# A change to a kernel

A Trainium2 kernel in Tile for eight cores. Each change is traced through the code before it is run; then its result is given, and at the end why.

## The inputs

From the reference program:

~~~python
kernel_name = 'mk_cond_seq_d2_seqx_r8_a4cafb'
~~~

The reference program's inputs, by name, type and shape, before any split over the cores:

~~~text
x: bfloat16 [16, 128, 128]
cond_1024: bfloat16 [16, 128]
L0_cond_W_ada: bfloat16 [128, 768]
L0_cond_b_ada: bfloat16 [768]
L0_cond_Wq: bfloat16 [128, 128]
L0_cond_bq: bfloat16 [128]
L0_cond_Wk: bfloat16 [128, 128]
L0_cond_bk: bfloat16 [128]
L0_cond_Wv: bfloat16 [128, 128]
L0_cond_bv: bfloat16 [128]
L0_cond_Wo: bfloat16 [128, 128]
L0_cond_bo: bfloat16 [128]
L0_cond_W1: bfloat16 [128, 512]
L0_cond_b1: bfloat16 [512]
L0_cond_W2: bfloat16 [512, 128]
L0_cond_b2: bfloat16 [128]
L1_cond_W_ada: bfloat16 [128, 128]
L1_cond_b_ada: bfloat16 [128]
L1_cond_ln1_g: bfloat16 [128]
L1_cond_ln1_b: bfloat16 [128]
L1_cond_Wqkv: bfloat16 [3072, 128]
L1_cond_qn_g: bfloat16 [64]
L1_cond_qn_b: bfloat16 [64]
L1_cond_kn_g: bfloat16 [64]
L1_cond_kn_b: bfloat16 [64]
L1_cond_Wout: bfloat16 [128, 1024]
L1_cond_mlp_g: bfloat16 [128]
L1_cond_mlp_b: bfloat16 [128]
L1_cond_Wgate: bfloat16 [8, 128]
L1_cond_fc1s: bfloat16 [8, 512, 128]
L1_cond_b1s: bfloat16 [8, 512]
L1_cond_fc2s: bfloat16 [8, 128, 512]
L1_cond_b2s: bfloat16 [8, 128]
~~~

## The kernel

This version passes the check below.

~~~python
import math
import numpy as np
import concourse.bass as bass
from concourse import mybir
dt = mybir.dt
F32, F32R, BF, F16 = dt.float32, dt.float32r, dt.bfloat16, dt.float16
AF = mybir.ActivationFunctionType
OP = mybir.AluOpType
AX = mybir.AxisListType
EPS = 1e-5
NPASS = 4
def input_shard_spec():
    m = ("core_a", "core_b", "hbm")
    return {"x": (m, None, None), "cond_1024": (m, None)}
CB = []
def consts():
    import ml_dtypes
    p = np.arange(128)
    idm = np.eye(128, dtype=np.float32)
    blk = (p[:, None] // 64 == p[None, :] // 64).astype(np.float32) / 64
    ns0 = np.zeros((128, 4), np.float32)
    ns1 = np.zeros((128, 8), np.float32)
    for c in range(4):
        ns0[32 * np.arange(4) + 24 + c, c] = -1
    for c in range(8):
        ns1[64 * np.arange(2) + c, c] = -1
    e0 = (p[:, None] == 0).astype(np.float32)
    b2 = (p[:, None] // 64 == np.arange(2)[None, :]).astype(np.float32) / 64
    parts = [idm, idm - blk, np.ones((128, 128), np.float32), ns0, ns1, e0, b2]
    CB.clear()
    o = 0
    for q in parts:
        CB.append((o, o + q.shape[1]))
        o += q.shape[1]
    parts.append(np.zeros((128, o % 2), np.float32))
    f = np.stack([-((p % 32 >= 16) & (p % 32 < 24)).astype(np.float32), -((p % 32 >= 8) & (p % 32 < 16)).astype(np.float32), p + 1.0, 0 * p], 1)
    return np.concatenate(parts, 1).astype(ml_dtypes.bfloat16), f.astype(np.float32)
def selconst():
    import ml_dtypes
    s = np.zeros((32, 16, 128), np.float32)
    for c in range(16):
        for t in range(2):
            s[2 * c + t, c, 64 * t:64 * t + 64] = 1
    return s.astype(ml_dtypes.bfloat16)
def bc(ap, dim, n):
    a = ap.unsqueeze(dim)
    shape = list(a.shape)
    shape[dim] = n
    return a.broadcast_to(shape)
def kernel(tc, ins, outs):
    nc = tc.nc
    V, S, G, T = nc.vector, nc.scalar, nc.gpsimd, nc.tensor
    L0 = lambda k: ins["L0_cond_" + k]
    L1 = lambda k: ins["L1_cond_" + k]
    RG = [list(range(8))]
    with tc.sbuf_pool(name="c", bufs=1) as cp, tc.sbuf_pool(name="w", bufs=2) as wp, tc.psum_pool(name="ps", bufs=1) as pp:
        def sb(shape, dtype, name):
            return cp.tile(shape, dtype, name=name)
        wz = sb([128, 512], BF, "wz")
        V.memset(wz[:].bitcast(dt.uint32), 0)
        def ps(b, dtype=F32):
            return pp.tile([128, 512 if dtype == F32 else 1024], dtype, name="ps%d" % b, tag="ps%d" % b, bufs=3 if b < 2 else 2)
        def row(h):
            return h[:].unsqueeze(0)
        def mm(out, lhsT, rhs, st, sp):
            T.matmul(out, lhsT, rhs, start=st, stop=sp)
        x = sb([128, 2, 128], BF, "x")
        nc.sync.dma_start(out=x[:], in_=ins["x"].rearrange("b n d -> n b d"))
        wada = sb([128, 768], BF, "wada")
        rowsA = sb([8, 128], BF, "rowsA")
        nc.scalar.dma_start(out=rowsA[0:2, :], in_=ins["cond_1024"][:, :])
        nc.scalar.dma_start(out=wada[:], in_=L0("W_ada")[:, :])
        nc.scalar.dma_start(out=rowsA[2:8, :], in_=L0("b_ada")[:].rearrange("(r d) -> r d", d=128))
        S.preload_act_table_set("natural_log_exp_and_others")
        ci, cf = consts()
        cbt = sb([128, ci.shape[1]], BF, "cbt")
        nc.sync.dma_start(out=cbt[:], in_=nc.inline_tensor(ci, name="constb")[:, :])
        cft = sb([128, cf.shape[1]], F32, "cft")
        wqkvo = sb([128, 4, 128], BF, "wqkvo")
        for i, k in enumerate(("Wq", "Wk", "Wv", "Wo")):
            nc.sync.dma_start(out=wqkvo[:, i, :], in_=L0(k)[:, :])
            if i == 1:
                nc.sync.dma_start(out=cft[:], in_=nc.inline_tensor(cf, name="constf")[:, :])
        epsc = sb([128, 1], F32, "epsc")
        G.memset(epsc[:], EPS)
        mhalf = sb([128, 1], F32, "mhalf")
        G.memset(mhalf[:], -0.5)
        brow = sb([128, 1280], BF, "brow")
        G.memset(brow[:].bitcast(dt.uint32), 0)
        off = {}
        o = 0
        for k, h, n in (("bq", L0("bq"), 128), ("bv", L0("bv"), 128), ("b_ada", L0("b_ada"), 768), ("bo", L0("bo"), 128), ("b2", L0("b2"), 128)):
            off[k] = o
            G.dma_start(out=brow[0:1, o:o + n], in_=row(h))
            o += n
        w1 = sb([128, 512], BF, "w1")
        nc.sync.dma_start(out=w1[:], in_=L0("W1")[:, :])
        w2 = sb([128, 4, 128], BF, "w2")
        nc.sync.dma_start(out=w2[:], in_=L0("W2").rearrange("(c p) d -> p c d", p=128))
        wpad = sb([128, 2, 16, 32], BF, "wpad")
        G.memset(wpad[:].rearrange("p a h e -> p (a h e)").bitcast(dt.uint32), 0)
        bqpad = sb([128, 16, 32], BF, "bqpad")
        G.memset(bqpad[:].rearrange("p h e -> p (h e)").bitcast(dt.uint32), 0)
        rowsB = sb([128, 128], BF, "rowsB")
        G.memset(rowsB[:].bitcast(dt.uint32), 0)
        cB = {}
        r = 0
        cB["b1"] = r
        G.dma_start(out=rowsB[r:r + 4, :], in_=L0("b1")[:].rearrange("(r d) -> r d", d=128))
        r += 4
        wqkv = sb([128, 16, 128], BF, "wqkv")
        for g in range(2):
            nc.sync.dma_start(out=wqkv[:, 8 * g:8 * g + 8, :], in_=L1("Wqkv")[1024 * g:1024 * g + 1024, :].rearrange("(c p) d -> p c d", p=128))
        for k, h in (("lb_ada", L1("b_ada")), ("ln1_g", L1("ln1_g")), ("ln1_b", L1("ln1_b")), ("mlp_g", L1("mlp_g")), ("mlp_b", L1("mlp_b"))):
            cB[k] = r
            nc.sync.dma_start(out=rowsB[r:r + 1, :], in_=row(h))
            r += 1
        for k in ("qn_b", "kn_g"):
            cB[k] = r
            nc.sync.dma_start(out=rowsB[r:r + 1, :].rearrange("r (t d) -> r t d", t=2), in_=bc(row(L1(k)), 1, 2))
            r += 1
        cB["wg"] = r
        nc.sync.dma_start(out=rowsB[r:r + 8, :], in_=L1("Wgate")[:, :])
        r += 8
        cB["b1s"] = r
        nc.sync.dma_start(out=rowsB[r:r + 32, :], in_=L1("b1s").rearrange("e (c d) -> (e c) d", d=128))
        r += 32
        grow = sb([128, 2, 64], BF, "grow")
        V.memset(grow[:].rearrange("p a d -> p (a d)").bitcast(dt.uint32), 0)
        nc.sync.dma_start(out=grow[0:1, 0, :], in_=row(L1("qn_g")))
        nc.sync.dma_start(out=grow[0:1, 1, :], in_=row(L1("kn_g")))
        sel = sb([128, 16, 128], BF, "sel")
        G.memset(sel[:].rearrange("p c d -> p (c d)").bitcast(dt.uint32), 0)
        nc.sync.dma_start(out=sel[0:32, :, :], in_=nc.inline_tensor(selconst(), name="constsel")[:, :, :])
        wada1 = sb([128, 128], BF, "wada1")
        nc.sync.dma_start(out=wada1[:], in_=L1("W_ada")[:, :])
        browS = sb([128, 1024], BF, "browS")
        wvT = sb([128, 1, 1024], BF, "wvT")
        nc.sync.dma_start_transpose(out=wvT[:], in_=L1("Wqkv")[2048:3072, :])
        woT = sb([128, 8, 128], BF, "woT")
        nc.sync.dma_start_transpose(out=woT[:], in_=L1("Wout")[:, :])
        fc1T = sb([128, 1, 4096], BF, "fc1T")
        nc.sync.dma_start_transpose(out=fc1T[:], in_=L1("fc1s").rearrange("e h d -> (e h) d"))
        fc2T = sb([128, 4, 1024], BF, "fc2T")
        nc.sync.dma_start_transpose(out=fc2T[:], in_=L1("fc2s").rearrange("e d h -> (e d) h"))
        idb, cen, onesb, nsel0, nsel1, e0c, blk2 = (cbt[:, o0:o1] for o0, o1 in CB)
        mq, mkk, t128 = (cft[:, i:i + 1] for i in range(3))
        id32 = sb([128, 128], F32, "id32")
        V.tensor_copy(id32[:], idb)
        id16 = sb([128, 128], F16, "id16")
        V.tensor_copy(id16[:], idb)
        e0b = e0c.broadcast_to([128, 128])
        def ln_stats(src, pool=False):
            st = wp.tile([128, 6], F32, name="st")
            ag = wp.tile([128, 2], F32, name="ag")
            rs = wp.tile([128, 1], F32, name="rs")
            V.bn_stats(st[:], src)
            V.bn_aggr(ag[:], st[:])
            if pool:
                G.tensor_scalar(rs[:], ag[:, 1:2], EPS, None, OP.add)
                G.tensor_tensor(rs[:], rs[:], mhalf[:], OP.pow)
            else:
                S.activation(rs[:], ag[:, 1:2], AF.Ln, bias=epsc[:])
                S.activation(rs[:], rs[:], AF.Exp, scale=-0.5)
            return ag, rs
        def ln_apply(src, dst, s):
            V.tensor_scalar(dst, src, s[0][:, 0:1], s[1][:], OP.subtract, OP.mult)
        def mod_hilo(b, src, scale, shift, name, act):
            p = ps(b)
            T.transpose(p[:, 0:128], src, id32[:])
            h32 = wp.tile([128, 128], F32, name="h32")
            hi = sb([128, 128], F16, name + "hi%d" % b)
            lo = sb([128, 128], F16, name + "lo%d" % b)
            if act:
                S.activation(h32[:], p[:, 0:128], AF.Identity, bias=shift, scale=scale)
            else:
                V.tensor_scalar(h32[:], p[:, 0:128], scale, shift, OP.mult, OP.add)
            V.tensor_copy(hi[:], h32[:])
            V.tensor_tensor(lo[:], h32[:], hi[:], OP.subtract)
            return hi, lo
        ET = mybir.EngineType
        man = tc.manual_schedule(engines={ET.PE, ET.Activation, ET.DVE, ET.Pool})
        man.__enter__()
        def adv(gen, label):
            while next(gen) != label:
                pass
        def warm(n, b=2):
            p = ps(b)
            for i in range(n):
                mm(p[:], wz[:, 0:128], wz[:], True, True)
        warm(7)
        pA = ps(2, BF)
        T.transpose(pA[:, 0:8], rowsA[:], idb[0:8, 0:8])
        colA = sb([128, 8], F32, "colA")
        cT = sb([128, 2], BF, "cT")
        ln0 = [sb([128, 128], F32, "ln0%d" % b) for b in range(2)]
        ln_apply(x[:, 0, :], ln0[0][:], ln_stats(x[:, 0, :]))
        V.tensor_copy(colA[:], pA[:, 0:8])
        V.tensor_copy(cT[:], colA[:, 0:2])
        ln_apply(x[:, 1, :], ln0[1][:], ln_stats(x[:, 1, :]))
        warm(2)
        pada = ps(2)
        for i, ch in enumerate((0, 1, 3, 4)):
            mm(pada[:, 2 * i:2 * i + 2], wada[:, ch * 128:(ch + 1) * 128], cT[:], True, True)
        ada = sb([128, 4, 2], F32, "ada")
        for i, ch in enumerate((0, 1, 3, 4)):
            V.tensor_scalar(ada[:, i, :], pada[:, 2 * i:2 * i + 2], colA[:, 2 + ch:3 + ch], float(i % 2), OP.add, OP.add)
        th = sb([128, 2], F32, "th")
        S.activation(th[:], colA[:, 0:2], AF.Exp, scale=-1.0)
        for i in range(2):
            V.tensor_copy(wpad[:, i, :, 0:24].rearrange("p h (r e) -> p h r e", r=3),
                          bc(wqkvo[:, i, :].rearrange("p (h e) -> p h e", h=16), 2, 3))
        vhi, vlo = sb([128, 2, 16, 9], F16, "vhi"), sb([128, 2, 16, 9], F16, "vlo")
        G.memset(vhi[:], 1.0)
        G.memset(vlo[:], 0.0)
        mx0 = sb([128, 2, 128], BF, "mx0")
        G.memset(mx0[:].rearrange("p b n -> p (b n)").bitcast(dt.uint32), 0)
        selq = sb([128, 8, 128], F16, "selq")
        rTs = [sb([128, 128], F16, "rT%d" % b) for b in range(2)]
        mx1 = sb([128, 2, 128], BF, "mx1")
        sc0 = 1.0 / math.sqrt(8.0)
        x1 = sb([128, 2, 128], F32, "x1")
        x1b = sb([128, 2, 128], F32, "x1b")
        xb = sb([128, 2, 128], F32, "xb")
        wog = sb([128, 2, 128], F32, "wog")
        gate = sb([128, 2, 2, 128], F32, "gate")
        w2g = sb([128, 2, 4, 128], F32, "w2g")
        gb2 = sb([128, 2, 128], F32, "gb2")
        bob2 = sb([128, 2, 128], F32, "bob2")
        def gates():
            pg = ps(2)
            for gi, ch in enumerate((2, 5)):
                for b in range(2):
                    dst = pg[:, (gi * 2 + b) * 128:(gi * 2 + b + 1) * 128]
                    mm(dst, cT[:, b:b + 1].broadcast_to([128, 128]), wada[:, ch * 128:(ch + 1) * 128], True, False)
                    mm(dst, e0b, brow[:, off["b_ada"] + ch * 128:off["b_ada"] + (ch + 1) * 128], False, True)
            pb = ps(2)
            mm(pb[:, 0:256], e0b, brow[:, off["bo"]:off["bo"] + 256], True, True)
            S.copy(gate[:].rearrange("p a b d -> p (a b d)"), pg[:])
            S.copy(bob2[:].rearrange("p a d -> p (a d)"), pb[:, 0:256])
            for b in range(2):
                G.tensor_tensor(wog[:, b, :], wqkvo[:, 3, :], gate[:, 0, b, :], OP.mult)
                G.tensor_tensor(xb[:, b, :], bob2[:, 0, :], gate[:, 0, b, :], OP.mult)
                G.tensor_tensor(xb[:, b, :], xb[:, b, :], x[:, b, :], OP.add)
            for b in range(2):
                G.tensor_tensor(gb2[:, b, :], bob2[:, 1, :], gate[:, 1, b, :], OP.mult)
            for b in range(2):
                G.tensor_tensor(w2g[:, b, :, :], w2[:], bc(gate[:, 1, b, :], 1, 4), OP.mult)
        def attn0(b):
            hi, lo = mod_hilo(b, ln0[b][:], ada[:, 1, b:b + 1], ada[:, 0, b:b + 1], "h0", b == 1)
            yield "h"
            qk = []
            for i, mcol in ((0, mq), (1, mkk)):
                dst = sb([128, 4, 128], F16, "qk%d%d" % (i, b))
                t1 = sb([128, 4, 128], F16, "qkt%d%d" % (i, b))
                p = ps(b)
                for c in range(4):
                    w = wpad[:, i, 4 * c:4 * c + 4, :].rearrange("p h e -> p (h e)")
                    d = p[:, c * 128:(c + 1) * 128]
                    mm(d, w, hi[:], True, False)
                    mm(d, w, lo[:], False, i == 1)
                    if i == 0:
                        mm(d, bqpad[:, 4 * c:4 * c + 4, :].rearrange("p h e -> p (h e)"), e0b, False, True)
                t1v = t1[:].rearrange("p c n -> p (c n)")
                S.copy(t1v, p[:])
                yield "qk"[i] + "p"
                V.scalar_tensor_tensor(dst[:].rearrange("p c n -> p (c n)"), t1v, mcol, p[:], OP.mult, OP.add)
                qk.append(dst)
                yield "qk"[i]
            Qp, Kp = qk
            p = ps(2)
            mm(p[:, 0:128], hi[:], wqkvo[:, 2, :], True, False)
            mm(p[:, 0:128], lo[:], wqkvo[:, 2, :], False, False)
            mm(p[:, 0:128], e0b, brow[:, off["bv"]:off["bv"] + 128], False, True)
            yield "vm"
            pv = p[:, 0:128].rearrange("p (h e) -> p h e", h=16)
            S.copy(vhi[:, b, :, 0:8], pv)
            yield "vh"
            V.tensor_tensor(vlo[:, b, :, 0:8], pv, vhi[:, b, :, 0:8], OP.subtract)
            yield "v"
            PT = sb([128, 4, 4, 128], F16, "PT0%d" % b)
            rsl = [slice(32 * j, 32 * j + 32) for j in range(4)]
            sp = [ps(b), ps(b), ps(b), ps(2)]
            for c in range(4):
                for j in range(4):
                    mm(sp[j][:, c * 128:(c + 1) * 128], Qp[rsl[j], c, :], Kp[rsl[j], c, :], True, True)
            yield "s"
            for j in range(4):
                V.tensor_reduce(mx0[:, b, 32 * j + 24:32 * j + 28], sp[j][:].rearrange("p (c k) -> p c k", c=4), AX.X, OP.max)
                yield "m%d" % j
            pm = ps(b, BF)
            T.transpose(pm[:, 0:128], mx0[:, b, :], idb)
            mT = wp.tile([128, 128], BF, name="mT")
            if b == 0:
                S.copy(mT[:], pm[:, 0:128])
            else:
                V.tensor_copy(mT[:], pm[:, 0:128])
            yield "mT"
            sp = [ps(b), ps(b), ps(b), ps(2)]
            for _ in range(3 - 2 * b):
                mm(sp[0][:], wz[:, 0:128], wz[:], True, True)
            for c in range(4):
                for j in range(4):
                    mm(sp[j][:, c * 128:(c + 1) * 128], Kp[rsl[j], c, :], Qp[rsl[j], c, :], True, False)
                for j in range(4):
                    mm(sp[j][:, c * 128:(c + 1) * 128], nsel0[rsl[j], c:c + 1].broadcast_to([32, 128]), mT[rsl[j], :], False, True)
            yield "st"
            for j in range(4):
                S.activation(PT[:, j, :, :].rearrange("p c q -> p (c q)"), sp[j][:], AF.Exp, scale=sc0)
                yield "e%d" % j
            p = ps(b)
            for j in range(4):
                for c in range(4):
                    h = 4 * c + j
                    mm(p[:, h * 9:(h + 1) * 9], PT[:, j, c, :], vhi[:, b, h, :], True, False)
                    mm(p[:, h * 9:(h + 1) * 9], PT[:, j, c, :], vlo[:, b, h, :], False, True)
            pv = p[:, 0:144].rearrange("p (h e) -> p h e", h=16)
            rc = wp.tile([128, 16], F32, name="rc")
            V.reciprocal(rc[:], pv[:, :, 8])
            O0 = wp.tile([128, 128], F32, name="O0")
            V.tensor_tensor(O0[:].rearrange("p (h e) -> p h e", h=16), pv[:, :, 0:8], bc(rc[:], 2, 8), OP.mult)
            yield "o"
            p = ps(b)
            T.transpose(p[:, 0:128], O0[:], id32[:])
            OT0 = wp.tile([128, 128], F32, name="OT0")
            S.copy(OT0[:], p[:, 0:128])
            yield "t"
            p = ps(b)
            mm(p[:, 0:128], OT0[:], wog[:, b, :], True, True)
            V.tensor_tensor(x1[:, b, :], p[:, 0:128], xb[:, b, :], OP.add)
            yield "x"
        wT = sb([128, 16, 128], F16, "wT")
        def copy(eng, dst, src):
            (S.copy if eng is S else eng.tensor_copy)(dst, src)
        def prep_w_mm(g, b):
            p = ps(b)
            for i in range(4):
                mm(p[:, i * 128:(i + 1) * 128], wqkv[:, 4 * g + i, :], cen, True, True)
            return p
        def prep_w_ev(g, p):
            V.tensor_copy(wT[:, 4 * g:4 * g + 4, :].rearrange("p c n -> p (c n)"), p[:])
        a0, a1 = attn0(0), attn0(1)
        adv(a0, "h")
        warm(1)
        adv(a1, "h")
        warm(3)
        gates()
        G.memset(mx1[:].rearrange("p b n -> p (b n)").bitcast(dt.uint32), 0)
        G.memset(selq[:].rearrange("p c d -> p (c d)").bitcast(dt.uint32), 0)
        for r_ in rTs:
            G.memset(r_[:].bitcast(dt.uint32), 0)
        G.memset(browS[:].bitcast(dt.uint32), 0)
        nc.sync.dma_start(out=browS[0:1, :], in_=L1("b2s")[:, :].rearrange("e d -> (e d)").unsqueeze(0))
        warm(1)
        V.tensor_copy(bqpad[0:1, :, 0:24].rearrange("p h (r e) -> p h r e", r=3),
                      bc(brow[0:1, off["bq"]:off["bq"] + 128].rearrange("p (h e) -> p h e", h=16), 2, 3))
        adv(a0, "qp")
        adv(a0, "q")
        adv(a0, "k")
        adv(a0, "vh")
        adv(a1, "qp")
        adv(a0, "v")
        adv(a1, "q")
        adv(a0, "s")
        adv(a1, "kp")
        adv(a0, "m0")
        adv(a0, "m1")
        adv(a1, "k")
        adv(a1, "vh")
        warm(4, 1)
        adv(a0, "m2")
        adv(a1, "v")
        adv(a0, "m3")
        adv(a1, "s")
        adv(a0, "mT")
        adv(a0, "st")
        for j in range(4):
            adv(a0, "e%d" % j)
        pw0 = prep_w_mm(0, 0)
        for j in range(4):
            adv(a1, "m%d" % j)
        adv(a1, "mT")
        pB = ps(0)
        mm(pB[:, 0:128], rowsB[:], idb, True, True)
        mm(pB[:, 128:256], wada1[:], idb, True, True)
        mm(pB[:, 256:384], e0b, grow[:].rearrange("p a d -> p (a d)"), True, True)
        adv(a1, "st")
        prep_w_ev(0, pw0)
        gk = sb([32, 2, 64], F32, "gk")
        V.tensor_copy(gk[:].rearrange("p a d -> p (a d)"), pB[0:32, 256:384])
        gq = sb([32, 64], F32, "gq")
        V.scalar_tensor_tensor(gq[:], gk[:, 0, :], 0.125, gk[:, 1, :], OP.mult, OP.mult)
        G.tensor_tensor(selq[0:32, :, :].rearrange("p c (t d) -> p (c t) d", t=2), sel[0:32, 0:8, :].rearrange("p c (t d) -> p (c t) d", t=2), bc(gq[:], 1, 16), OP.mult)
        colB = sb([128, 128], F32, "colB")
        V.tensor_copy(colB[:], pB[:, 0:128])
        wada1T = sb([128, 128], F32, "wada1T")
        V.tensor_copy(wada1T[:], pB[:, 128:256])
        V.tensor_scalar(th[:], th[:], 1.0, None, OP.add)
        V.reciprocal(th[:], th[:])
        silu = sb([128, 2], F32, "silu")
        V.tensor_tensor(silu[:], th[:], colA[:, 0:2], OP.mult)
        cb = lambda k, i=0: colB[:, cB[k] + i:cB[k] + i + 1]
        qB = sb([128, 1], F32, "qB")
        V.tensor_scalar(qB[:], cb("qn_b"), cb("kn_g"), 0.125, OP.mult, OP.mult)
        adv(a0, "o")
        pw1 = prep_w_mm(1, 2)
        warm(4, 0)
        for j in range(4):
            adv(a1, "e%d" % j)
        adv(a0, "t")
        prep_w_ev(1, pw1)
        S.preload_act_table_set("gelu_and_others")
        pw = ps(2)
        mm(pw[:, 0:2], wada1T[:], silu[:], True, True)
        adv(a0, "x")
        lnf = [sb([128, 128], F32, "lnf%d" % b) for b in range(2)]
        s0 = ln_stats(x1[:, 0, :], True)
        G.tensor_tensor(x1b[:, 0, :], x1[:, 0, :], gb2[:, 0, :], OP.add)
        sh1 = sb([128, 2], F32, "sh1")
        V.tensor_scalar(sh1[:], pw[:, 0:2], cb("lb_ada"), cb("ln1_b"), OP.add, OP.add)
        adv(a1, "o")
        warm(4)
        ln_apply(x1[:, 0, :], lnf[0][:], s0)
        adv(a1, "t")
        warm(3)
        hl0 = mod_hilo(0, lnf[0][:], ada[:, 3, 0:1], ada[:, 2, 0:1], "h0b", False)
        adv(a1, "x")
        s1 = ln_stats(x1[:, 1, :], True)
        G.tensor_tensor(x1b[:, 1, :], x1[:, 1, :], gb2[:, 1, :], OP.add)
        x2 = sb([128, 2, 128], F32, "x2")
        def ffn1(b, hl):
            hi, lo = hl
            p = ps(b)
            mm(p[:].rearrange("p (c n) -> p c n", c=4), rowsB[:], bc(idb[:, cB["b1"]:cB["b1"] + 4], 2, 128), True, False)
            for c in range(4):
                d = p[:, c * 128:(c + 1) * 128]
                mm(d, w1[:, c * 128:(c + 1) * 128], hi[:], False, False)
                mm(d, w1[:, c * 128:(c + 1) * 128], lo[:], False, c == 3)
            y = sb([128, 4, 128], F32, "y0%d" % b)
            for c2 in range(2):
                S.activation(y[:, 2 * c2:2 * c2 + 2, :].rearrange("p c n -> p (c n)"), p[:, c2 * 256:(c2 + 1) * 256], AF.Gelu)
            return y
        def ffn2(b, y):
            p = ps(b)
            for c in range(4):
                mm(p[:, 0:128], y[:, c, :], w2g[:, b, c, :], c == 0, c == 3)
            V.tensor_tensor(x2[:, b, :], p[:, 0:128], x1b[:, b, :], OP.add)
        x3 = sb([128, 2, 128], F32, "x3")
        v1s, h1s = {}, {}
        def vproj(b):
            v1s[b] = sb([128, 1024], F16, "v1%d" % b)
            for g in range(2):
                p = ps(b)
                mm(p[:], h1s[b][:], wvT[:, 0, 512 * g:512 * g + 512], True, True)
                S.copy(v1s[b][:, g * 512:(g + 1) * 512], p[:])
        def attn1(b):
            ln = wp.tile([128, 128], F16, name="lnh")
            s = ln_stats(x2[:, b, :], b == 0)
            yield "ln"
            ln_apply(x2[:, b, :], ln[:], s)
            p = ps(b, F16)
            T.transpose(p[:, 0:128], ln[:], id16[:])
            h1 = sb([128, 128], F16, "h1%d" % b)
            V.tensor_scalar(h1[:], p[:, 0:128], cb("ln1_g"), sh1[:, b:b + 1], OP.mult, OP.add)
            h1s[b] = h1
            yield "h"
            raw = sb([128, 16, 128], F16, "raw%d" % b)
            qk = sb([128, 16, 128], F16, "qkn%d" % b)
            sq = sb([128, 16, 128], BF, "sq%d" % b)
            for u in range(4):
                p = ps(b)
                for i in range(4):
                    mm(p[:, i * 128:(i + 1) * 128], wT[:, 4 * u + i, :], h1[:], True, True)
                rw = raw[:, 4 * u:4 * u + 4, :].rearrange("p c n -> p (c n)")
                sqv = sq[:, 4 * u:4 * u + 4, :].rearrange("p c n -> p (c n)")
                S.copy(rw, p[:])
                if u == 0:
                    G.tensor_tensor(sqv, rw, rw, OP.mult)
                elif u == 3:
                    S.activation(sqv, p[:], AF.Square)
                else:
                    V.tensor_tensor(sqv, rw, rw, OP.mult)
                yield "u%d" % u
            pvv = ps(2)
            for c in (4, 5, 6, 7, 8, 9, 10, 11, 0, 1, 2, 3, 12, 13, 14, 15):
                mm(pvv[:, 2 * c:2 * c + 2], sq[:, c, :], blk2, True, True)
            lr = wp.tile([128, 32], F32, name="lr")
            S.activation(lr[:], pvv[:, 0:32], AF.Ln, bias=epsc[:])
            rr = wp.tile([128, 32], F16, name="rr")
            S.activation(rr[:], lr[:], AF.Exp, scale=-0.5)
            yield "rr"
            p = ps(2, F16)
            T.transpose(p[0:32, 0:128], rr[:], id16[:])
            rT = rTs[b]
            S.copy(rT[0:32, :], p[0:32, 0:128])
            yield "rT"
            def norm(u):
                p = ps(b)
                for i in range(4):
                    c = 4 * u + i
                    mm(p[:, i * 128:(i + 1) * 128], selq[:, c, :] if c < 8 else sel[:, c, :], rT[:], True, True)
                dst = qk[:, 4 * u:4 * u + 4, :].rearrange("p c n -> p (c n)")
                rw = raw[:, 4 * u:4 * u + 4, :].rearrange("p c n -> p (c n)")
                if u == 0:
                    V.tensor_tensor(dst, p[:], rw, OP.mult)
                else:
                    rb = wp.tile([128, 512], F16, name="rb")
                    S.copy(rb[:], p[:])
                    V.tensor_tensor(dst, rb[:], rw, OP.mult)
                if u < 2:
                    V.tensor_scalar(dst, dst, qB[:], None, OP.add)
            hs = [slice(0, 64), slice(64, 128)]
            def smax(g, hp):
                rs_ = slice(64 * hp, 64 * hp + 64)
                p = ps(b)
                for i in range(4):
                    c = 4 * g + i
                    mm(p[:, i * 128:(i + 1) * 128], qk[rs_, c, :], qk[rs_, 8 + c, :], True, True)
                V.tensor_reduce(mx1[:, b, 64 * hp + 4 * g:64 * hp + 4 * g + 4], p[:].rearrange("p (c k) -> p c k", c=4), AX.X, OP.max)
            norm(0)
            norm(2)
            yield "n0"
            norm(1)
            yield "n1"
            smax(0, 0)
            norm(3)
            yield "n2"
            smax(0, 1)
            smax(1, 0)
            yield "s2"
            smax(1, 1)
            yield "s3"
            pm = ps(b, BF)
            T.transpose(pm[:, 0:128], mx1[:, b, :], idb)
            mT = wp.tile([128, 128], BF, name="mT")
            S.copy(mT[:], pm[:, 0:128])
            yield "mT"
            PT = sb([128, 2, 8, 128], F16, "PT1%d" % b)
            On = sb([128, 8, 2, 64], F16, "On%d" % b)
            OT = sb([128, 8, 128], F16, "OT%d" % b)
            def st(g):
                sp = [ps(b), ps(b)]
                for i in range(4):
                    c = 4 * g + i
                    for hp in range(2):
                        mm(sp[hp][:, i * 128:(i + 1) * 128], qk[hs[hp], 8 + c, :], qk[hs[hp], c, :], True, False)
                    for hp in range(2):
                        mm(sp[hp][:, i * 128:(i + 1) * 128], nsel1[hs[hp], c:c + 1].broadcast_to([64, 128]), mT[hs[hp], :], False, True)
                for hp in range(2):
                    S.activation(PT[:, hp, 4 * g:4 * g + 4, :].rearrange("p c q -> p (c q)"), sp[hp][:], AF.Exp)
            def av(g):
                po = ps(b)
                pz = ps(2)
                for hp in range(2):
                    for i in range(4):
                        c = 4 * g + i
                        h = 2 * c + hp
                        mm(po[:, (2 * i + hp) * 64:(2 * i + hp + 1) * 64], PT[:, hp, c, :], v1s[b][:, h * 64:(h + 1) * 64], True, True)
                        mm(pz[:, 2 * i + hp:2 * i + hp + 1], PT[:, hp, c, :], onesb[:, 0:1], True, True)
                rz = wp.tile([128, 8], F32, name="rz")
                V.reciprocal(rz[:], pz[:, 0:8])
                V.tensor_tensor(On[:, 4 * g:4 * g + 4, :, :].rearrange("p c t d -> p (c t) d"), po[:].rearrange("p (h d) -> p h d", h=8), bc(rz[:], 2, 64), OP.mult)
            def tr(g):
                p = ps(b, F16)
                for i in range(4):
                    T.transpose(p[:, i * 128:(i + 1) * 128], On[:, 4 * g + i, :, :].rearrange("p t d -> p (t d)"), id16[:])
                (V.tensor_copy if b == 0 else S.copy)(OT[:, 4 * g:4 * g + 4, :].rearrange("p c n -> p (c n)"), p[:, 0:512])
            st(0)
            yield "st0"
            st(1)
            yield "st1"
            av(0)
            yield "av0"
            av(1)
            yield "av1"
            tr(0)
            yield "tr0"
            tr(1)
            yield "tr1"
            p = ps(b)
            for c in range(8):
                mm(p[:, 0:128], OT[:, c, :], woT[:, c, :], c == 0, c == 7)
            V.tensor_tensor(x3[:, b, :], p[:, 0:128], x2[:, b, :], OP.add)
            yield "x"
        y0 = ffn1(0, hl0)
        pw2 = prep_w_mm(2, 2)
        warm(2)
        ln_apply(x1[:, 1, :], lnf[1][:], s1)
        hl1 = mod_hilo(1, lnf[1][:], ada[:, 3, 1:2], ada[:, 2, 1:2], "h0b", False)
        prep_w_ev(2, pw2)
        ffn2(0, y0)
        b0, b1 = attn1(0), attn1(1)
        adv(b0, "ln")
        y1 = ffn1(1, hl1)
        S.preload_act_table_set("natural_log_exp_and_others")
        adv(b0, "h")
        pw3 = prep_w_mm(3, 2)
        prep_w_ev(3, pw3)
        ffn2(1, y1)
        adv(b0, "u0")
        adv(b1, "ln")
        adv(b0, "u1")
        warm(1)
        adv(b1, "h")
        adv(b0, "u2")
        adv(b0, "u3")
        adv(b1, "u0")
        warm(1)
        adv(b0, "rr")
        adv(b1, "u1")
        adv(b0, "rT")
        adv(b1, "u2")
        warm(1)
        adv(b1, "u3")
        adv(b0, "n0")
        warm(1)
        adv(b0, "n1")
        adv(b1, "rr")
        adv(b0, "n2")
        adv(b1, "rT")
        warm(1)
        adv(b0, "s2")
        adv(b1, "n0")
        warm(1)
        adv(b0, "s3")
        vproj(0)
        adv(b1, "n1")
        warm(1)
        adv(b0, "mT")
        adv(b1, "n2")
        vproj(1)
        adv(b0, "st0")
        adv(b1, "s2")
        adv(b0, "st1")
        adv(b1, "s3")
        warm(1)
        adv(b0, "av0")
        adv(b1, "mT")
        warm(1)
        adv(b1, "st0")
        adv(b0, "av1")
        adv(b0, "tr0")
        warm(1)
        adv(b1, "st1")
        adv(b0, "tr1")
        adv(b1, "av0")
        adv(b1, "av1")
        adv(b0, "x")
        adv(b1, "tr0")
        warm(1)
        adv(b1, "tr1")
        adv(b1, "x")
        man.__exit__(None, None, None)
        gT = sb([128, 256], BF, "gT")
        for b in range(2):
            ln = wp.tile([128, 128], BF, name="lnb")
            ln_apply(x3[:, b, :], ln[:], ln_stats(x3[:, b, :]))
            p = ps(b, BF)
            T.transpose(p[:, 0:128], ln[:], idb)
            V.tensor_scalar(gT[:, b * 128:(b + 1) * 128], p[:, 0:128], cb("mlp_g"), cb("mlp_b"), OP.mult, OP.add)
        pr = sb([128, 16], F32, "pr")
        pg = ps(2)
        gl = sb([128, 2, 8], F32, "gl")
        gm = sb([128, 2], F32, "gm")
        ge = sb([128, 2, 8], F32, "ge")
        gs = sb([128, 2], F32, "gs")
        for b in range(2):
            p = ps(b)
            T.transpose(p[:, 0:128], x3[:, b, :], id32[:])
            tT = wp.tile([128, 128], F32, name="tT")
            S.copy(tT[:], p[:, 0:128])
            mm(pg[:, b * 8:(b + 1) * 8], tT[:], colB[:, cB["wg"]:cB["wg"] + 8], True, True)
        pv = pg[:, 0:16].rearrange("p (b e) -> p b e", b=2)
        V.tensor_reduce(gm[:], pv, AX.X, OP.max)
        V.tensor_tensor(gl[:], pv, bc(gm[:], 2, 8), OP.subtract)
        gexp = S.activation(ge[:], gl[:], AF.Exp)
        V.tensor_reduce(gs[:], ge[:], AX.X, OP.add)
        gr = sb([128, 2], F32, "gr")
        V.reciprocal(gr[:], gs[:])
        V.tensor_tensor(pr[:].rearrange("p (e b) -> p b e", e=8), ge[:], bc(gr[:], 2, 8), OP.mult)
        with tc.issue_after(gexp.ins):
            S.preload_act_table_set("gelu_apprx_tanh_and_others")
        pex = sb([128, 16], F32, "pex")
        with tc.collective(replica_groups=RG, shared_outs=[pex[:]], sems=1) as cc:
            (recv,) = cc.sems
            inc = cc.remote_dma_broadcast_einops(pex[:].rearrange("p (r b) -> p r b", r=8), pr[:], remote_sem=recv, rearrange="R p (S b) -> S p R b")
            cc.wait_inc(recv, inc, acquire=[pex[:]])
        pv2 = sb([128, 2048], F32, "pv2")
        for g in (2, 0, 3, 1):
            p = ps(g % 2)
            for i in range(4):
                T.transpose(p[:, i * 128:(i + 1) * 128], pex[:, 4 * g + i:4 * g + i + 1].broadcast_to([128, 128]), id32[:])
            dst = pv2[:, g * 512:(g + 1) * 512]
            if g >= 2:
                S.copy(dst, p[:])
            else:
                V.tensor_copy(dst, p[:])
        lo_ = sb([128, NPASS + 1], F32, "lo_")
        V.memset(lo_[:, 0:1], 0.0)
        W = 1.0 + 1e-6
        junk = sb([128, 1024], BF, "junk")
        junk2 = sb([128, 1024], BF, "junk2")
        thr = wp.tile([128, 1], F32, name="thr")
        V.tensor_scalar(thr[:], t128, W / 129.0, None, OP.mult)
        for k in range(NPASS):
            step = W / 129.0
            ct = wp.tile([128, 1], F32, name="ct")
            sg = wp.tile([128, 1], F32, name="sg")
            S.activation(junk2[:], pv2[:, 1024:], AF.Sign, bias=thr[:], scale=-1.0, accum_out=sg[:])
            V.tensor_scalar(junk[:], pv2[:, 0:1024], thr[:], None, OP.is_ge, OP.add, accum_out=ct[:])
            need = wp.tile([128, 1], F32, name="need")
            G.tensor_scalar(need[:], sg[:], 0.5, -256.0, OP.mult, OP.add)
            base = wp.tile([128, 1], F32, name="base")
            if k < NPASS - 1:
                V.tensor_scalar(base[:], t128, step / 129.0, lo_[:, k:k + 1], OP.mult, OP.add)
            ind = wp.tile([128, 1], BF, name="ind")
            V.tensor_scalar(ind[:], ct[:], need[:], None, OP.is_ge)
            p = ps(2)
            mm(p[:, 0:1], onesb, ind[:], True, True)
            if k < NPASS - 1:
                thr = wp.tile([128, 1], F32, name="thr")
                V.tensor_scalar(thr[:], p[:, 0:1], step, base[:], OP.mult, OP.add)
            V.tensor_scalar(lo_[:, k + 1:k + 2], p[:, 0:1], step, lo_[:, k:k + 1], OP.mult, OP.add)
            W = step
        thx = sb([128, 8], F32, "thx")
        with tc.collective(replica_groups=RG, shared_outs=[thx[:]], sems=1) as cc:
            (recv,) = cc.sems
            inc = cc.remote_dma_broadcast_einops(thx[:], lo_[:, NPASS:NPASS + 1], remote_sem=recv, repeat="R p f -> S p (R f)")
            cc.wait_inc(recv, inc, acquire=[thx[:]])
        Ysb = [sb([128, 8, 128], F16, "Y%d" % b) for b in range(2)]
        for hf in range(2):
            Y = [ps(b) for b in range(2)]
            for b in range(2):
                mm(Y[b][:], e0b, browS[:, hf * 512:(hf + 1) * 512], True, False)
            for e in range(4 * hf, 4 * hf + 4):
                a = wp.tile([128, 4, 256], BF, name="a")
                for c2 in range(2):
                    p = ps(c2)
                    r0 = cB["b1s"] + 4 * e + 2 * c2
                    mm(p[:].rearrange("p (c n) -> p c n", c=2), rowsB[:], bc(idb[:, r0:r0 + 2], 2, 256), True, False)
                    for i in range(2):
                        mm(p[:, i * 256:(i + 1) * 256], fc1T[:, 0, (4 * e + 2 * c2 + i) * 128:(4 * e + 2 * c2 + i + 1) * 128], gT[:], False, i == 1)
                    S.activation(a[:, 2 * c2:2 * c2 + 2, :].rearrange("p c n -> p (c n)"), p[:], AF.Gelu_apprx_tanh)
                for b in range(2):
                    for c in range(4):
                        mm(Y[b][:, (e % 4) * 128:(e % 4 + 1) * 128], a[:, c, b * 128:(b + 1) * 128], fc2T[:, c, 128 * e:128 * e + 128], False, e % 4 == 3 and c == 3)
            for b in range(2):
                V.tensor_copy(Ysb[b][:, 4 * hf:4 * hf + 4, :].rearrange("p e d -> p (e d)"), Y[b][:])
        wgt = sb([128, 8, 2], F32, "wgt")
        wgh = sb([128, 2, 8], F16, "wgh")
        prv = pr[:].rearrange("p (e b) -> p e b", e=8)
        V.tensor_tensor(wgt[:], prv, bc(thx[:], 2, 2), OP.is_ge)
        V.tensor_tensor(wgh[:].rearrange("p b e -> p e b"), wgt[:], prv, OP.mult)
        mine = [sb([128, 128], BF, "mine%d" % b) for b in range(2)]
        every = [sb([128, 8, 128], BF, "every%d" % b) for b in range(2)]
        for b in range(2):
            yw = sb([128, 8, 128], F16, "yw%d" % b)
            V.tensor_tensor(yw[:], Ysb[b][:], bc(wgh[:, b, :], 2, 128), OP.mult)
            p = ps(b)
            for e in range(8):
                mm(p[:, 0:128], id16[:], yw[:, e, :], e == 0, e == 7)
            V.tensor_tensor(mine[b][:], p[:, 0:128], x3[:, b, :], OP.add)
        with tc.collective(replica_groups=RG, shared_outs=[every[0][:], every[1][:]], sems=2) as cc:
            inc = [cc.remote_dma_broadcast_einops(every[b][:], mine[b][:], remote_sem=cc.sems[b], repeat="R p f -> S p R f") for b in range(2)]
            for b in range(2):
                cc.wait_inc(cc.sems[b], inc[b], acquire=[every[b][:]])
        for b in range(2):
            nc.sync.dma_start(out=outs[0].rearrange("(r b) n d -> b n r d", r=8)[b], in_=every[b][:])
~~~

## The check

Each version is built for the chip and then run in the instruction-level simulator with its race detector on. The run must end, and the outputs must be finite and agree with the reference within bounds. A version can fail by a data race, a semaphore race, a deadlock, NaN or inf, wrong values, a read of memory that it has not written, or a refusal by the build. The simulator fills memory that was never written with NaN and refuses most reads of bytes that still belong to an earlier tile. Tile gives a tile its slot at its first write; tiles of one tag take their slots in the order in which the code first writes them, while other ready work may be reordered; a deadlock over slots is found when the kernel is built. The race detector takes semaphore waits and drains, with what follows from them, as order. Queue order serves between TensorE's matmuls and transposes, except in the row-tile case below; on another engine it does not order a compute instruction's write after an earlier compute instruction's read, whatever the distance. It also counts as data races, when nothing orders them, two engines on one PSUM bank and 32-partition quadrant, reads included; two matmuls from different row tiles of one tiling mode into one bank and quadrant; and two Pool instructions in which different Q7 cores both read or both write the same 16 partitions, the cores being counted from each operand's start partition. A wait on an engine's compute instruction covers its earlier compute instructions. Most reads of SBUF or PSUM bytes last written under another tensor's name are refused, padding included.

## Change 1, to the kernel above

~~~diff
--- before.py
+++ after.py
@@ -13,6 +13,7 @@
     m = ("core_a", "core_b", "hbm")
     return {"x": (m, None, None), "cond_1024": (m, None)}
 CB = []
+STEP = []
 def consts():
     import ml_dtypes
     p = np.arange(128)
@@ -42,6 +43,13 @@
         for t in range(2):
             s[2 * c + t, c, 64 * t:64 * t + 64] = 1
     return s.astype(ml_dtypes.bfloat16)
+def rowconst():
+    w, out = 1.0 + 1e-6, []
+    for k in range(NPASS):
+        w /= 129.0
+        STEP.append(w)
+        out.append((np.arange(128) + 1) * w)
+    return np.broadcast_to(np.concatenate(out)[None, :], (128, 128 * NPASS)).astype(np.float32).copy()
 def bc(ap, dim, n):
     a = ap.unsqueeze(dim)
     shape = list(a.shape)
@@ -132,6 +140,9 @@
         sel = sb([128, 16, 128], BF, "sel")
         G.memset(sel[:].rearrange("p c d -> p (c d)").bitcast(dt.uint32), 0)
         nc.sync.dma_start(out=sel[0:32, :, :], in_=nc.inline_tensor(selconst(), name="constsel")[:, :, :])
+        STEP.clear()
+        rows = sb([128, NPASS, 128], F32, "rows")
+        nc.sync.dma_start(out=rows[:].rearrange("p k t -> p (k t)"), in_=nc.inline_tensor(rowconst(), name="constrow")[:, :])
         wada1 = sb([128, 128], BF, "wada1")
         nc.sync.dma_start(out=wada1[:], in_=L1("W_ada")[:, :])
         browS = sb([128, 1024], BF, "browS")
@@ -645,121 +656,177 @@
         adv(b0, "tr1")
         adv(b1, "av0")
         adv(b1, "av1")
-        adv(b0, "x")
-        adv(b1, "tr0")
-        warm(1)
-        adv(b1, "tr1")
-        adv(b1, "x")
-        man.__exit__(None, None, None)
         gT = sb([128, 256], BF, "gT")
-        for b in range(2):
-            ln = wp.tile([128, 128], BF, name="lnb")
-            ln_apply(x3[:, b, :], ln[:], ln_stats(x3[:, b, :]))
-            p = ps(b, BF)
-            T.transpose(p[:, 0:128], ln[:], idb)
-            V.tensor_scalar(gT[:, b * 128:(b + 1) * 128], p[:, 0:128], cb("mlp_g"), cb("mlp_b"), OP.mult, OP.add)
         pr = sb([128, 16], F32, "pr")
-        pg = ps(2)
-        gl = sb([128, 2, 8], F32, "gl")
-        gm = sb([128, 2], F32, "gm")
+        prv = pr[:].rearrange("p (e b) -> p e b", e=8)
         ge = sb([128, 2, 8], F32, "ge")
-        gs = sb([128, 2], F32, "gs")
-        for b in range(2):
+        gm, gs, gr = (sb([128, 2], F32, n) for n in ("gm", "gs", "gr"))
+        halfb = sb([128, 128], BF, "halfb")
+        G.memset(halfb[:], 0.5)
+        lo_ = sb([128, NPASS + 1], F32, "lo_")
+        G.memset(lo_[:, 0:1], -0.5 * STEP[-1])
+        pgs = {}
+        def gate_a(b):
             p = ps(b)
             T.transpose(p[:, 0:128], x3[:, b, :], id32[:])
             tT = wp.tile([128, 128], F32, name="tT")
             S.copy(tT[:], p[:, 0:128])
-            mm(pg[:, b * 8:(b + 1) * 8], tT[:], colB[:, cB["wg"]:cB["wg"] + 8], True, True)
-        pv = pg[:, 0:16].rearrange("p (b e) -> p b e", b=2)
-        V.tensor_reduce(gm[:], pv, AX.X, OP.max)
-        V.tensor_tensor(gl[:], pv, bc(gm[:], 2, 8), OP.subtract)
-        gexp = S.activation(ge[:], gl[:], AF.Exp)
-        V.tensor_reduce(gs[:], ge[:], AX.X, OP.add)
-        gr = sb([128, 2], F32, "gr")
-        V.reciprocal(gr[:], gs[:])
-        V.tensor_tensor(pr[:].rearrange("p (e b) -> p b e", e=8), ge[:], bc(gr[:], 2, 8), OP.mult)
-        with tc.issue_after(gexp.ins):
-            S.preload_act_table_set("gelu_apprx_tanh_and_others")
+            pgs[b] = ps(2)
+            mm(pgs[b][:, 0:8], tT[:], colB[:, cB["wg"]:cB["wg"] + 8], True, True)
+        def gate_b(b):
+            V.tensor_reduce(gm[:, b:b + 1], pgs[b][:, 0:8], AX.X, OP.max, negate=True)
+            S.activation(ge[:, b, :], pgs[b][:, 0:8], AF.Exp, bias=gm[:, b:b + 1], accum_out=gs[:, b:b + 1])
+        def gate_c(b):
+            V.reciprocal(gr[:, b:b + 1], gs[:, b:b + 1])
+            V.tensor_scalar(prv[:, :, b], ge[:, b, :], gr[:, b:b + 1], None, OP.mult)
+        lnb = [sb([128, 128], BF, "lnb%d" % b) for b in range(2)]
+        def ln_t(b):
+            p = ps(b, BF)
+            T.transpose(p[:, 0:128], lnb[b][:], idb)
+            V.tensor_scalar(gT[:, b * 128:(b + 1) * 128], p[:, 0:128], cb("mlp_g"), cb("mlp_b"), OP.mult, OP.add)
+        adv(b0, "x")
+        adv(b1, "tr0")
+        gate_a(0)
+        sm0 = ln_stats(x3[:, 0, :])
+        adv(b1, "tr1")
+        gate_b(0)
+        ln_apply(x3[:, 0, :], lnb[0][:], sm0)
+        gate_c(0)
+        adv(b1, "x")
+        gate_a(1)
+        ln_t(0)
+        sm1 = ln_stats(x3[:, 1, :])
+        gate_b(1)
+        S.preload_act_table_set("gelu_apprx_tanh_and_others")
+        ln_apply(x3[:, 1, :], lnb[1][:], sm1)
+        gate_c(1)
         pex = sb([128, 16], F32, "pex")
         with tc.collective(replica_groups=RG, shared_outs=[pex[:]], sems=1) as cc:
             (recv,) = cc.sems
             inc = cc.remote_dma_broadcast_einops(pex[:].rearrange("p (r b) -> p r b", r=8), pr[:], remote_sem=recv, rearrange="R p (S b) -> S p R b")
             cc.wait_inc(recv, inc, acquire=[pex[:]])
-        pv2 = sb([128, 2048], F32, "pv2")
-        for g in (2, 0, 3, 1):
-            p = ps(g % 2)
-            for i in range(4):
-                T.transpose(p[:, i * 128:(i + 1) * 128], pex[:, 4 * g + i:4 * g + i + 1].broadcast_to([128, 128]), id32[:])
-            dst = pv2[:, g * 512:(g + 1) * 512]
-            if g >= 2:
-                S.copy(dst, p[:])
-            else:
-                V.tensor_copy(dst, p[:])
-        lo_ = sb([128, NPASS + 1], F32, "lo_")
-        V.memset(lo_[:, 0:1], 0.0)
-        W = 1.0 + 1e-6
-        junk = sb([128, 1024], BF, "junk")
-        junk2 = sb([128, 1024], BF, "junk2")
-        thr = wp.tile([128, 1], F32, name="thr")
-        V.tensor_scalar(thr[:], t128, W / 129.0, None, OP.mult)
-        for k in range(NPASS):
-            step = W / 129.0
-            ct = wp.tile([128, 1], F32, name="ct")
-            sg = wp.tile([128, 1], F32, name="sg")
-            S.activation(junk2[:], pv2[:, 1024:], AF.Sign, bias=thr[:], scale=-1.0, accum_out=sg[:])
-            V.tensor_scalar(junk[:], pv2[:, 0:1024], thr[:], None, OP.is_ge, OP.add, accum_out=ct[:])
-            need = wp.tile([128, 1], F32, name="need")
-            G.tensor_scalar(need[:], sg[:], 0.5, -256.0, OP.mult, OP.add)
-            base = wp.tile([128, 1], F32, name="base")
+        ln_t(1)
+        Y = [[ps(b), None] for b in range(2)]
+        F = [ps(b) for b in range(2)]
+        for b in range(2):
+            Y[b][1] = ps(b)
+        C = [ps(2) for _ in range(2)]
+        acts = {}
+        def ybias(hf):
+            for b in range(2):
+                mm(Y[b][hf][:], e0b, browS[:, hf * 512:(hf + 1) * 512], True, False)
+        def fc1(u):
+            e, c2 = divmod(u, 2)
+            act = wp.tile([128, 2, 256], BF, name="act", bufs=4)
+            acts[u] = act
+            for i in range(2):
+                c = 4 * e + 2 * c2 + i
+                d = F[c2][:, i * 256:(i + 1) * 256]
+                mm(d, fc1T[:, 0, c * 128:(c + 1) * 128], gT[:], True, True)
+                S.activation(act[:, i, :], d, AF.Gelu_apprx_tanh, bias=cb("b1s", c))
+        def fc2(u):
+            e, c2 = divmod(u, 2)
+            for b in range(2):
+                for i in range(2):
+                    mm(Y[b][e // 4][:, (e % 4) * 128:(e % 4 + 1) * 128], acts[u][:, i, b * 128:(b + 1) * 128],
+                       fc2T[:, 2 * c2 + i, 128 * e:128 * e + 128], False, e % 4 == 3 and c2 == 1 and i == 1)
+        cA, cP, cD1, cD2 = (0, 2), (2, 6), (6, 13), (13, 16)
+        ind = sb([128, 16, 128], BF, "ind")
+        vp = [pex] + [sb([128, 16], F32, "vp%d" % k) for k in range(1, NPASS)]
+        junk = sb([128, 128], BF, "junk")
+        cnts = sb([128, NPASS], F32, "cnts")
+        def cmp(k):
+            for eng, (c0, c1) in ((G, cP), (V, cD1), (V, cD2)):
+                n = c1 - c0
+                eng.tensor_tensor(ind[:, c0:c1, :], bc(vp[k][:, c0:c1], 2, 128), bc(rows[:, k, :], 1, n), OP.is_ge)
+            for c in range(*cA):
+                S.activation(ind[:, c, :], rows[:, k, :], AF.Sign, bias=vp[k][:, c:c + 1], scale=-1.0)
+        def cnt_mm(k, c0, c1):
+            for c in range(c0, c1):
+                mm(C[0][:, k * 128:(k + 1) * 128], halfb[:] if c < cA[1] else onesb, ind[:, c, :], c == 0, c == 15)
+        def upd(k):
+            V.tensor_scalar(junk[:], C[0][:, k * 128:(k + 1) * 128], 256.0 - 64 * (cA[1] - cA[0]), None, OP.is_ge, OP.add, accum_out=cnts[:, k:k + 1])
             if k < NPASS - 1:
-                V.tensor_scalar(base[:], t128, step / 129.0, lo_[:, k:k + 1], OP.mult, OP.add)
-            ind = wp.tile([128, 1], BF, name="ind")
-            V.tensor_scalar(ind[:], ct[:], need[:], None, OP.is_ge)
-            p = ps(2)
-            mm(p[:, 0:1], onesb, ind[:], True, True)
-            if k < NPASS - 1:
-                thr = wp.tile([128, 1], F32, name="thr")
-                V.tensor_scalar(thr[:], p[:, 0:1], step, base[:], OP.mult, OP.add)
-            V.tensor_scalar(lo_[:, k + 1:k + 2], p[:, 0:1], step, lo_[:, k:k + 1], OP.mult, OP.add)
-            W = step
+                V.scalar_tensor_tensor(vp[k + 1][:], cnts[:, k:k + 1].broadcast_to([128, 16]), -STEP[k], vp[k][:], OP.mult, OP.add)
+        def lo_upd(k):
+            V.tensor_scalar(lo_[:, k + 1:k + 2], cnts[:, k:k + 1], STEP[k], lo_[:, k:k + 1], OP.mult, OP.add)
+        ybias(0)
+        fc1(0)
+        cmp(0)
+        fc1(1)
+        fc1(2)
+        fc2(0)
+        fc1(3)
+        cnt_mm(0, 0, 13)
+        cnt_mm(0, 13, 16)
+        upd(0)
+        fc2(1)
+        cmp(1)
+        lo_upd(0)
+        fc1(4)
+        fc2(2)
+        fc1(5)
+        fc2(3)
+        cnt_mm(1, 0, 13)
+        fc1(6)
+        cnt_mm(1, 13, 16)
+        upd(1)
+        fc2(4)
+        cmp(2)
+        lo_upd(1)
+        fc1(7)
+        fc2(5)
+        ybias(1)
+        fc1(8)
+        fc2(6)
+        cnt_mm(2, 0, 13)
+        fc1(9)
+        cnt_mm(2, 13, 16)
+        upd(2)
+        fc2(7)
+        cmp(3)
+        lo_upd(2)
+        fc1(10)
+        fc2(8)
+        fc1(11)
+        fc2(9)
+        cnt_mm(3, 0, 13)
+        fc1(12)
+        cnt_mm(3, 13, 16)
+        upd(3)
+        lo_upd(3)
         thx = sb([128, 8], F32, "thx")
         with tc.collective(replica_groups=RG, shared_outs=[thx[:]], sems=1) as cc:
             (recv,) = cc.sems
             inc = cc.remote_dma_broadcast_einops(thx[:], lo_[:, NPASS:NPASS + 1], remote_sem=recv, repeat="R p f -> S p (R f)")
             cc.wait_inc(recv, inc, acquire=[thx[:]])
-        Ysb = [sb([128, 8, 128], F16, "Y%d" % b) for b in range(2)]
-        for hf in range(2):
-            Y = [ps(b) for b in range(2)]
-            for b in range(2):
-                mm(Y[b][:], e0b, browS[:, hf * 512:(hf + 1) * 512], True, False)
-            for e in range(4 * hf, 4 * hf + 4):
-                a = wp.tile([128, 4, 256], BF, name="a")
-                for c2 in range(2):
-                    p = ps(c2)
-                    r0 = cB["b1s"] + 4 * e + 2 * c2
-                    mm(p[:].rearrange("p (c n) -> p c n", c=2), rowsB[:], bc(idb[:, r0:r0 + 2], 2, 256), True, False)
-                    for i in range(2):
-                        mm(p[:, i * 256:(i + 1) * 256], fc1T[:, 0, (4 * e + 2 * c2 + i) * 128:(4 * e + 2 * c2 + i + 1) * 128], gT[:], False, i == 1)
-                    S.activation(a[:, 2 * c2:2 * c2 + 2, :].rearrange("p c n -> p (c n)"), p[:], AF.Gelu_apprx_tanh)
-                for b in range(2):
-                    for c in range(4):
-                        mm(Y[b][:, (e % 4) * 128:(e % 4 + 1) * 128], a[:, c, b * 128:(b + 1) * 128], fc2T[:, c, 128 * e:128 * e + 128], False, e % 4 == 3 and c == 3)
-            for b in range(2):
-                V.tensor_copy(Ysb[b][:, 4 * hf:4 * hf + 4, :].rearrange("p e d -> p (e d)"), Y[b][:])
+        fc2(10)
+        fc1(13)
+        fc2(11)
+        fc1(14)
+        fc2(12)
+        fc1(15)
+        fc2(13)
+        fc2(14)
+        fc2(15)
         wgt = sb([128, 8, 2], F32, "wgt")
-        wgh = sb([128, 2, 8], F16, "wgh")
-        prv = pr[:].rearrange("p (e b) -> p e b", e=8)
         V.tensor_tensor(wgt[:], prv, bc(thx[:], 2, 2), OP.is_ge)
-        V.tensor_tensor(wgh[:].rearrange("p b e -> p e b"), wgt[:], prv, OP.mult)
+        V.tensor_tensor(wgt[:], wgt[:], prv, OP.mult)
         mine = [sb([128, 128], BF, "mine%d" % b) for b in range(2)]
         every = [sb([128, 8, 128], BF, "every%d" % b) for b in range(2)]
+        yw = [sb([128, 8, 128], F16, "yw%d" % b) for b in range(2)]
         for b in range(2):
-            yw = sb([128, 8, 128], F16, "yw%d" % b)
-            V.tensor_tensor(yw[:], Ysb[b][:], bc(wgh[:, b, :], 2, 128), OP.mult)
-            p = ps(b)
             for e in range(8):
-                mm(p[:, 0:128], id16[:], yw[:, e, :], e == 0, e == 7)
-            V.tensor_tensor(mine[b][:], p[:, 0:128], x3[:, b, :], OP.add)
+                src = Y[b][e // 4][:, (e % 4) * 128:(e % 4 + 1) * 128]
+                if e < 4:
+                    V.tensor_scalar(yw[b][:, e, :], src, wgt[:, e, b:b + 1], None, OP.mult)
+                else:
+                    S.activation(yw[b][:, e, :], src, AF.Copy, scale=wgt[:, e, b:b + 1])
+        for b in range(2):
+            for e in range(8):
+                mm(C[1][:, b * 128:(b + 1) * 128], id16[:], yw[b][:, e, :], e == 0, e == 7)
+            V.tensor_tensor(mine[b][:], C[1][:, b * 128:(b + 1) * 128], x3[:, b, :], OP.add)
+        man.__exit__(None, None, None)
         with tc.collective(replica_groups=RG, shared_outs=[every[0][:], every[1][:]], sems=2) as cc:
             inc = [cc.remote_dma_broadcast_einops(every[b][:], mine[b][:], remote_sem=cc.sems[b], repeat="R p f -> S p R f") for b in range(2)]
             for b in range(2):
~~~

### Trace

1. Hunks in order.
 - `STEP`, `rowconst()`: host-side steps and a [128, 512] fp32 table.
 - `rows` SBUF tile, 2048 B per partition, filled by an SP DMA.
 - Tail after `adv(b1, "av1")`: the gate is split into `gate_a/b/c` and `ln_t` and interleaved with b1's end; tags ps0, ps1, ps2.
 - `man.__exit__` moves to just before the last collective, so the `pex` and `thx` collectives lie inside manual scheduling.
 - The search drops `pv2` and uses `ind`, `vp`, `cnts`, `C[0]`, `rows`.
 - FFN: `Y[b][0]`, `F[b]`, `Y[b][1]` on ps0/ps1; `act` tag with 4 buffers; b1s becomes an ACT bias.
 - Combine: reads `Y` in PSUM, writes `yw`, sums in `C[1]`.

2. Is `STEP` filled before use? `STEP.clear()` precedes `rowconst()`, which is evaluated as an argument of the DMA line. `G.memset(lo_[:, 0:1], -0.5 * STEP[-1])` comes much later. STEP = W/129, W/129², W/129³, W/129⁴, about 7.75e-3, 6.0e-5, 4.66e-7, 3.6e-9. These equal the old steps.

3. PSUM slots: ps0 and ps1 have three each, ps2 two. Tag ps0 is created as `Y[0][0]`, `F[0]`, `Y[0][1]`. First writes are `ybias(0)`, `fc1(0)`, `ybias(1)`, the same order. All three stay live to their last use, exactly three slots. Earlier ps0 tiles (`gate_a(0)`, `ln_t(0)`) have their readers earlier in the order. For ps1, `F[1]` is written at `fc1(1)`, before `ybias(1)`. ps2 holds pgs[0] and pgs[1], both read by `gate_b`; then `C[0]` at `cnt_mm(0,0,13)` and `C[1]` in the combine. No circular wait over banks.

4. `act`, 4 slots. `fc1(4)` reuses the slot of act 0, and `fc2(0)` is already issued. `fc1(8)` needs `fc2(4)`, issued before `fc1(7)`. `fc1(12)` needs `fc2(8)`, issued after `fc1(10)`. `fc1(15)` needs `fc2(11)`, issued after `fc1(13)`. Each need is earlier in PE order, so no deadlock there.

5. Do accumulation groups clear each other? `ybias` starts over all 512 columns of a bank and every `fc2` there has start False; nothing else writes it. `C[0]` holds four 128-column regions: `cnt_mm(k, 0, 13)` starts at c=0 and `(13, 16)` continues, with only matmuls to other banks between. Region 1's start clears bits of region 0, but region 0 is complete and its data stays. In `F[c2]` each half is a single matmul with start True. In `C[1]` the b=0 group ends before b=1 starts. The zero region the Trainium skill's PSUM page describes takes no partial sum.

6. Can two engines meet in a bank? `F[c2]` half 1 is written by PE while ACT reads half 0. That is a same-bank pair within one tile, which Tile serializes by bank; the same holds for `upd` reading `C[0]` and for DVE reading half of `C[1]`. In the combine DVE takes e<4 (`Y[b][0]`) and ACT e≥4 (`Y[b][1]`), separate banks. In `gate_b` DVE and ACT read `pgs[b]`, with ACT ordered by `gm` as its bias.

7. Count arithmetic. `ind[p,c,t]` is vp[p,c] ≥ rows[t] for c 2..15, weight 1. For c 0..1 ACT gives Sign(vp − row), weight 0.5: the count minus 64 per column. The total is count − 128, and the test constant is 256 − 64·2 = 128, so count ≥ 256. The old test, `ct >= 0.5*sg - 256` with count2 = 512 − 0.5·sg, also means count ≥ 256. The ranges (0,2), (2,6), (6,13), (13,16) cover all 16 columns. 0.5, ±1 and 1 are exact in bf16, and the sums stay in fp32.

8. Next pass: `vp[k+1] = cnts*(-STEP[k]) + vp[k]`, compared with (t+1)·STEP[k+1]. That equals comparing the value with lo + (t+1)·step. `lo_` grows by cnts·STEP[k] from −half of the last step. For a value near 0.2 one fp32 ulp is 1.5e-8, above the last step, so the half step can vanish and `lo_` may land an ulp above the 256th value, dropping one token for one expert. The old `thr` and `lo_` also used different associations at this precision. A small risk of wrong values stays open.

9. Writers before readers. `ind` is wholly written by G, V and ACT before `cnt_mm`. `vp[0]` is `pex`, acquired through `cc.wait_inc`; `vp[1..3]` come from `upd`. `lo_` column 0 is a memset and k+1 comes from `lo_upd(k)`. `ge`, `gs`, `gm`, `gr` are written per column b before use. `gT` halves come from `ln_t(0)` and `ln_t(1)`, both before `fc1(0)`. `colB` columns for b1s: 4+5+2+8 = 19, plus 0..31, ends at 50, within rows loaded by DMA.

10. Shapes and operands. `bc(vp[k][:, c0:c1], 2, 128)` is [128,n,128] and `bc(rows[:, k, :], 1, n)` matches. `prv[:, :, b]` is [128,8] with step 2. The Pool `tensor_tensor` has SBUF operands only, all starting at partition 0, so each core keeps its own 16 partitions. `yw` is fp16 in SBUF; PSUM is written by PE only. AF.Copy with a [P,1] scale fits the ACTIVATE form in the Trainium skill's ScalarE page. `negate=True` on the reduce gives −max, the needed Exp bias.

11. Activation tables: both `ln_stats` (Ln, Exp) and both `gate_b` (Exp) precede the gelu_apprx_tanh preload. Sign, Gelu_apprx_tanh and Copy follow; Sign was used under that set before.

12. `cmp(k+1)` overwrites `ind` after `cnt_mm(k)` read it: a WAR across engines that Tile tracks, with `vp[k+1]` itself depending on `C[0]`. `junk` is rewritten only by DVE, with tracked WAW.

13. Collectives in the manual region: on every core the `pr` broadcast follows `gate_c(1)`, and the `thx` broadcast follows `lo_upd(3)`. No producer of either lies after its wait in program order, whichever engine waits. `pex` and `thx` are each filled once, so no late remote write can overtake a reader. How the builder places ready signals inside manual scheduling is not printed.

14. SBUF shrinks: `pv2` (8192 B), `junk`/`junk2` (4096 B) and `Ysb` (4096 B) go; `rows` (2048 B) and `ind` (4096 B) come. `act` 4×1024 B replaces `a` 2×2048 B.

15. Forecast: a pass. The riskiest new access is the three long-lived banks per tag, closed by first writes following creation order in `ybias(0)`, `fc1(0)`, `ybias(1)`. The remaining doubts are the fp32 tail of `lo_` and collectives under manual order.

Verdict before the run: it passes the check (chance of passing: 76 in 100).

### Result

The version was refused by the build.

~~~text
AssertionError: tensor_tensor on nc.gpsimd: is_ge with in0 dt.float32, in1 dt.float32 and out dt.bfloat16 has no Pool-engine datapath: with a floating-point out the Pool engine runs only pow, or add, subtract and mult on floating-point inputs (neuron-cc: NCC_IBIR766 "the Pool engine only supports pow/add/subtract/mult for float TensorTensor", or NCC_IXCG966 / NCC_IXCG083 when in0 is a 32- or 64-bit integer); use nc.vector.tensor_tensor
~~~

## Trying a fix

The message refuses an `is_ge` `tensor_tensor` on `nc.gpsimd` with two float32 inputs and a bfloat16 output: with a floating-point output, Pool runs only pow, add, subtract and mult. In `cmp(k)`, the first loop entry is `(G, cP)`. It makes Pool compare `vp[k]` and `rows`, both F32, into columns 2 to 5 of `ind`, which is BF. That entry set off the refusal; the older Pool `tensor_tensor` calls and the one writing `selq` use mult, add or pow. A repair must write those four columns as 0 or 1, because `cnt_mm` weights them with `onesb` and `upd` tests against 128. The Vector engine supplies exactly that comparison. Moving them to the Sign columns would also need new weights and a new constant.

~~~diff
--- before.py
+++ after.py
@@ -737,5 +737,5 @@
         cnts = sb([128, NPASS], F32, "cnts")
         def cmp(k):
-            for eng, (c0, c1) in ((G, cP), (V, cD1), (V, cD2)):
+            for eng, (c0, c1) in ((V, cP), (V, cD1), (V, cD2)):
                 n = c1 - c0
                 eng.tensor_tensor(ind[:, c0:c1, :], bc(vp[k][:, c0:c1], 2, 128), bc(rows[:, k, :], 1, n), OP.is_ge)
~~~

All three `is_ge` calls now run on the Vector engine, so the refused operation is gone and columns 0 to 15 keep their writers, weights and count. No space is added, and every write of `ind` still precedes its matmuls. The first fault may have hidden another refusal, such as one on `negate=True` or on Copy with a pointer scale. The rounding of `lo_` below one fp32 ulp is the other doubt; a pass remains more likely. Chance of passing: 73 in 100.

The patched version passed the check.

The run confirms that `cmp` builds with its first group on `V`, and the outputs pass; the patched version was not run on a chip. The patch cures the fault but gives up Pool's share of the comparison. The try says that columns 0 to 15 "keep their writers"; columns 2 to 5 do not, since their writer changes from Pool to the Vector engine, while their values, weights and count stay. The try says that Sign columns "would also need new weights and a new constant"; both already follow from `cA` in `cnt_mm` and `upd`, so widening `cA` is another place to mend.

## Why change 1 failed

The deciding rule comes from the build's message: whether Pool may run a `tensor_tensor` depends on the op together with its input and output dtypes, and a comparison with a floating-point output is outside the list. Before the change these lines were safe because the search counted with `V.tensor_scalar` and `S.activation`, and Pool only computed `need` from a multiply and an add.

On a chip. The build refuses this version, so no program exists and nothing reaches a chip.

The trace in hindsight. Step 10 went wrong. It took up the very instruction ("The Pool `tensor_tensor` has SBUF operands only, all starting at partition 0") and checked memory, start partition and broadcast shapes, but not whether Pool has the op for those dtypes. The printed code gave grounds for doubt, though no proof: every earlier `G.tensor_tensor` uses mult, add, or pow, while each `is_ge` in the passing kernel is issued on `V`. The exact rule is stated by the message.

Steps 7 and 12 hold. The clause of step 12 on `vp[k+1]` can be spelled out: `cmp(k+1)` reads `vp[k+1]`, which follows `upd(k)`, which follows the last matmul of pass k. Step 8's rounding doubt did not show in the patched version, which keeps the same `lo_` arithmetic; one passing run does not rule it out for other inputs. Step 15 ranked bank lifetimes as the riskiest access and left the new Pool op out of its doubts.

To carry over. When a change moves an elementwise op to Pool, check the op together with its input and output dtypes and its instruction form, as well as memory and partitions: an op that the Vector engine runs may have no Pool form.
